# A change to a kernel

A Trainium2 kernel in Tile for eight cores. Each change is traced through the code before it is run; then its result is given, and at the end why.

## The inputs

From the reference program:

~~~python
kernel_name = 'mk_adj_preln_d2_adj_512_f85b59'
def setup_float32(seed: int = 0):
    np.random.seed(seed)
    _w = jnp.asarray
    def _rec_inputs():
        import jax
        import jax.numpy as jnp
        _gk = jax.random.key(0)
        x = -0.0003929 + 0.9999 * jax.random.normal(jax.random.fold_in(_gk, 1), (128, 128, 512), jnp.float32)
        _w = (1.0 + jnp.arange(128, dtype=jnp.float32)) ** -0.5
        _w = _w / _w.mean()
        _pij = jnp.clip(0.0625 * _w[:, None] * _w[None, :], 0.0, 1.0)
        _a = jax.random.uniform(jax.random.fold_in(_gk, 2), (128, 128)) < _pij
        _a = jnp.logical_or(_a, jnp.swapaxes(_a, -1, -2))
        _a = jnp.logical_or(_a, jnp.eye(128, dtype=bool))
        _af = _a.astype(jnp.float32)
        _af = _af * jax.random.uniform(jax.random.fold_in(_gk, 3), (128, 128), jnp.float32, 0.05, 1)
        adj = _af
        return x, adj
    x, adj = _rec_inputs()
    def _L0_gnn_setup():
        import jax, jax.numpy as jnp
        import numpy as np
        B, N, F_IN, F_OUT = (16, 2048, 512, 512)
        key = jax.random.key(0)
        k1, k2, k3 = jax.random.split(key, 3)
        x = jax.random.normal(k1, (B, N, F_IN), dtype=jnp.float32)
        adj = jax.random.uniform(k2, (N, N), dtype=jnp.float32)
        bound = np.sqrt(6.0 / F_OUT)
        weight = jax.random.uniform(k3, (F_IN, F_OUT), dtype=jnp.float32, minval=-bound, maxval=bound)
        bias = jnp.zeros((F_OUT,), dtype=jnp.float32)
        return {'x': x, 'adj': adj, 'weight': weight, 'bias': bias}
    _L0_gnn_all = _L0_gnn_setup()
    _L0_gnn_in = {k: v for k, v in _L0_gnn_all.items() if k in ('weight', 'bias', )}
    del _L0_gnn_all
    def _L1_gnn_setup():
        import jax, jax.numpy as jnp
        import numpy as np
        B, N, D, H = (4, 2048, 512, 8)
        HD = D // H
        key = jax.random.key(0)
        ks = jax.random.split(key, 10)
        x = jax.random.normal(ks[0], (B, N, D), dtype=jnp.float32)
        adj = (jax.random.uniform(ks[1], (N, N)) < 0.1).astype(jnp.float32)
        s = 1.0 / np.sqrt(D)
        Wq = jax.random.normal(ks[2], (D, D), dtype=jnp.float32) * s
        Wk = jax.random.normal(ks[3], (D, D), dtype=jnp.float32) * s
        Wv = jax.random.normal(ks[4], (D, D), dtype=jnp.float32) * s
        Wo = jax.random.normal(ks[5], (D, D), dtype=jnp.float32) * s
        bq = jnp.zeros((D,), jnp.float32)
        bk = jnp.zeros((D,), jnp.float32)
        bv = jnp.zeros((D,), jnp.float32)
        bo = jnp.zeros((D,), jnp.float32)
        return {'x': x, 'adj': adj, 'Wq': Wq, 'bq': bq, 'Wk': Wk, 'bk': bk, 'Wv': Wv, 'bv': bv, 'Wo': Wo, 'bo': bo}
    _L1_gnn_all = _L1_gnn_setup()
    _L1_gnn_in = {k: v for k, v in _L1_gnn_all.items() if k in ('Wq', 'bq', 'Wk', 'bk', 'Wv', 'bv', 'Wo', 'bo', )}
    del _L1_gnn_all
    return {
        "x": x,
        "adj": adj,
        "L0_gnn_weight": _L0_gnn_in["weight"],
        "L0_gnn_bias": _L0_gnn_in["bias"],
        "L1_gnn_Wq": _L1_gnn_in["Wq"],
        "L1_gnn_bq": _L1_gnn_in["bq"],
        "L1_gnn_Wk": _L1_gnn_in["Wk"],
        "L1_gnn_bk": _L1_gnn_in["bk"],
        "L1_gnn_Wv": _L1_gnn_in["Wv"],
        "L1_gnn_bv": _L1_gnn_in["bv"],
        "L1_gnn_Wo": _L1_gnn_in["Wo"],
        "L1_gnn_bo": _L1_gnn_in["bo"],
    }
def setup_inputs():
    return {k: jnp.asarray(v).astype(jnp.bfloat16) for k, v in setup_float32(0).items()}
~~~

## The kernel

This version passes the check below.

~~~python
import heapq
from concourse import mybir
from concourse.libnrt import (
    PhysicalAddress,
    get_dma_mask_from_physical,
    logical_to_physical_core_id,
)
from concourse.masks import make_identity
F32 = mybir.dt.float32
BF16 = mybir.dt.bfloat16
ALU = mybir.AluOpType
ACTF = mybir.ActivationFunctionType
POOL = mybir.EngineType.Pool
ENGINES = {
    mybir.EngineType.PE, mybir.EngineType.DVE, mybir.EngineType.Activation, POOL,
}
NC = 8
B, N, D, H, HD = 128, 128, 512, 8, 64
NB = B // NC
C = D // 128
EPS = 1e-5
GROUPS = (2,) * 8
NV = 8
ND = 6
BUFS = dict(tr=2, o=1, x1c=8)
X = dict(
    x=[2.9, 5.0] + [7.5] * 2 + [10.5] * 4 + [14.0] * 4 + [16.0] * 4,
    at=4.7, b0=3.0, w0=4.8, wq=6.8, wk=9.0, wv=10.5, wo=13.0,
)
PE_, DVE_, ACT_, PL_ = "PE", "DVE", "ACT", "PL"
LAT_X = 0.22
LAT_SELF = {PE_: 0.0, DVE_: 0.13, ACT_: 0.13, PL_: 0.10}
class Plan:
    def __init__(self, bufs):
        self.bufs = bufs
        self.ops = {}
        self.users = {}
    def op(self, key, engines, deps=(), alloc=(), use=(), ready=0.0, due=None):
        self.ops[key] = dict(
            eng=engines, deps=list(deps), alloc=list(alloc), use=list(use) + list(alloc),
            ready=ready, due=due,
        )
        for u in self.ops[key]["use"]:
            self.users.setdefault(u, set()).add(key)
    def run(self):
        ops = self.ops
        succ = {k: [] for k in ops}
        for k, o in ops.items():
            for d in o["deps"]:
                succ[d].append(k)
        due = {}
        def get_due(k):
            st = [k]
            while st:
                k = st[-1]
                if k in due:
                    st.pop()
                    continue
                todo = [s for s in succ[k] if s not in due]
                if todo:
                    st.extend(todo)
                    continue
                o = ops[k]
                v = o["due"] if o["due"] is not None else 1e9
                for s in succ[k]:
                    v = min(v, due[s] - LAT_X)
                due[k] = v - min(o["eng"].values())
                st.pop()
        for k in ops:
            get_due(k)
        engs = [PE_, ACT_, DVE_, PL_]
        free_at = dict.fromkeys(engs, 0.0)
        end, where = {}, {}
        left = {u: set(s) for u, s in self.users.items()}
        freed = {}
        rot = {t: [] for t in self.bufs}
        pend = {e: [] for e in engs}
        for k in sorted(ops, key=lambda k: due[k]):
            for e in ops[k]["eng"]:
                pend[e].append(k)
        out = []
        t = 0.0
        n = len(ops)
        events = [0.0]
        seen = {0.0}
        def push(x):
            x = round(x, 4)
            if x not in seen:
                seen.add(x)
                heapq.heappush(events, x)
        for o in ops.values():
            if o["ready"]:
                push(o["ready"])
        while len(out) < n:
            if not events:
                stuck = [k for k in sorted(ops, key=lambda k: due[k]) if k not in where][:12]
                raise RuntimeError(f"plan is stuck at {t}: {stuck}")
            t = heapq.heappop(events)
            for e in engs:
                if free_at[e] > t + 1e-9:
                    continue
                for k in pend[e]:
                    o = ops[k]
                    if o["ready"] > t + 1e-9:
                        continue
                    ok = True
                    for d in o["deps"]:
                        if d not in end:
                            ok = False
                            break
                        lat = LAT_SELF[e] if where[d] == e else LAT_X
                        if end[d] + lat > t + 1e-6:
                            push(end[d] + lat)
                            ok = False
                            break
                    if not ok:
                        continue
                    for tag, inst in o["alloc"]:
                        r = rot[tag]
                        i = len(r) - self.bufs[tag]
                        if i >= 0:
                            f = freed.get((tag, r[i]))
                            if f is None or f + LAT_X > t + 1e-6:
                                if f is not None:
                                    push(f + LAT_X)
                                ok = False
                                break
                    if not ok:
                        continue
                    for tag, inst in o["alloc"]:
                        rot[tag].append(inst)
                    d = o["eng"][e]
                    where[k] = e
                    end[k] = t + d
                    free_at[e] = t + d
                    push(t + d)
                    for u in o["use"]:
                        left[u].discard(k)
                        freed_t = max(t + d, freed.get(("x",) + u, 0))
                        freed[("x",) + u] = freed_t
                        if not left[u]:
                            freed[u] = freed_t
                    out.append((t, len(out), e, k))
                    for ee in o["eng"]:
                        pend[ee].remove(k)
                    break
        self.end, self.where, self.due = end, where, due
        self.span = max(end.values())
        return [(e, k, t) for t, _, e, k in sorted(out)]
def build(GROUPS, P=7.4, BUFS=None, X=None, flex=True):
    bufs = dict(mm=3, tr=1, s0=1, s1=1, o=2, h1=2, ar=2, xb=2, ahT=2, x1=4, h2=2, x1c=11,
                h2T=2, qT=2, kT=2, t=8, pr=4, pT=4, on=2, oT=2, y=4)
    bufs.update(BUFS or {})
    for i in range(8):
        bufs[f"vt{i}"] = 1
    p = Plan(bufs)
    NB = sum(GROUPS)
    where, first = {}, []
    for k, n in enumerate(GROUPS):
        first.append(len(where))
        for bb in range(n):
            where[len(where)] = (k, bb)
    C, H = 4, 8
    xarr = X["x"]
    def evac(a, d):
        return {ACT_: a, DVE_: d} if flex else {ACT_: a}
    p.op(("at",), {DVE_: 0.3}, ready=X["at"])
    p.op(("cbc",), {PE_: 1.3}, ready=X["wo"], alloc=[("mm", "cbc")])
    p.op(("cbce",), {ACT_: 0.48}, deps=[("cbc",)], use=[("mm", "cbc")])
    for j in range(NB):
        k, bb = where[j]
        f, n = first[k], GROUPS[k]
        p.op(("bs1", j), {DVE_: 0.6}, ready=xarr[j])
        p.op(("ba1", j), {DVE_: 0.07}, deps=[("bs1", j)])
        p.op(("h1", j), {DVE_: 0.26}, deps=[("ba1", j)], alloc=[("h1", j)])
        p.op(("rs1", j), {PL_: 0.78}, deps=[("ba1", j)])
        p.op(("ar", j), {PL_: 0.34}, deps=[("rs1", j), ("at",)], alloc=[("ar", j)])
        p.op(("xb", j), {PL_: 1.1}, ready=max(xarr[j], X["b0"]), alloc=[("xb", j)])
        p.op(("ah", j), {PE_: 0.27}, deps=[("h1", j), ("ar", j)],
             alloc=[("mm", ("ah", j))], use=[("h1", j), ("ar", j)])
        p.op(("ahe", j), evac(0.48, 0.6), deps=[("ah", j)], alloc=[("ahT", j)],
             use=[("mm", ("ah", j))])
        p.op(("w0", j), {PE_: 1.05}, deps=[("ahe", j)], ready=X["w0"],
             alloc=[("mm", ("w0", j))], use=[("ahT", j)])
        p.op(("x1", j), {DVE_: 0.6}, deps=[("w0", j), ("xb", j)], alloc=[("x1", j)],
             use=[("mm", ("w0", j)), ("xb", j)])
        p.op(("bs2", j), {DVE_: 0.6}, deps=[("x1", j)], use=[("x1", j)])
        p.op(("ba2", j), {DVE_: 0.07}, deps=[("bs2", j)])
        p.op(("rs2", j), {PL_: 0.78}, deps=[("ba2", j)])
        p.op(("h2", j), {DVE_: 0.32}, deps=[("rs2", j), ("ba2", j)], alloc=[("h2", j)],
             use=[("x1", j)])
        p.op(("x1c", j), {PL_: 1.1}, deps=[("x1", j), ("cbce",)], alloc=[("x1c", j)],
             use=[("x1", j)])
        p.op(("ht", j), {PE_: 0.27}, deps=[("h2", j)], alloc=[("tr", ("ht", j))],
             use=[("h2", j)])
        p.op(("hte", j), evac(0.48, 0.6),
             deps=[("ht", j)] + ([("hte", f)] if bb else []),
             alloc=[] if bb else [("h2T", k)], use=[("tr", ("ht", j)), ("h2T", k)])
        p.op(("v", j), {PE_: 1.05}, deps=[("hte", j)], ready=X["wv"],
             alloc=[("mm", ("v", j))], use=[("h2T", k)])
        p.op(("ve", j), evac(0.48, 0.6), deps=[("v", j)], alloc=[(f"vt{j % 8}", j)],
             use=[("mm", ("v", j))])
    for k, n in enumerate(GROUPS):
        js = range(first[k], first[k] + n)
        for oc in range(C):
            for w in range(2):
                u = (k, w, oc)
                p.op(("qk",) + u, {PE_: 0.263 * n}, deps=[("hte", j) for j in js],
                     ready=X[("wq", "wk")[w]], alloc=[("mm", ("qk",) + u)], use=[("h2T", k)])
                tag = ("qT", "kT")[w]
                p.op(("qke",) + u, evac(0.145 + 0.107 * n, 0.13 + 0.133 * n),
                     deps=[("qk",) + u] + ([("qke", k, w, 0)] if oc else []),
                     alloc=[] if oc else [(tag, k)],
                     use=[("mm", ("qk",) + u), (tag, k)])
    for b in range(NB):
        k, bb = where[b]
        p.op(("s", b), {PE_: 0.4}, deps=[("qke", k, w, oc) for w in range(2) for oc in range(C)],
             alloc=[("s0", b), ("s1", b)], use=[("qT", k), ("kT", k)])
        for n in range(H):
            p.op(("mx", b, n), {DVE_: 0.21}, deps=[("s", b)], alloc=[("t", (b, n))],
                 use=[(f"s{n // 4}", b)])
            g = n // 4
            lead = n % 4 == 0
            p.op(("ex", b, n), {ACT_: 0.29},
                 deps=[("mx", b, n)] + ([] if lead else [("ex", b, g * 4)]),
                 alloc=[("pr", (b, g))] if lead else [], use=[("t", (b, n)), ("pr", (b, g))])
        for g in range(2):
            p.op(("pt", b, g), {PE_: 0.27}, deps=[("ex", b, g * 4 + i) for i in range(4)],
                 alloc=[("tr", ("pt", b, g))], use=[("pr", (b, g))])
            p.op(("pte", b, g), evac(0.48, 0.6), deps=[("pt", b, g)], alloc=[("pT", (b, g))],
                 use=[("tr", ("pt", b, g))])
            p.op(("pv", b, g), {PE_: 0.15}, deps=[("pte", b, g), ("ve", b)],
                 alloc=[("o", (b, g))], use=[("pT", (b, g)), (f"vt{b % 8}", b)])
            p.op(("rec", b, g), {DVE_: 0.09}, deps=[("pv", b, g)], use=[("o", (b, g))])
            p.op(("mul", b, g), {DVE_: 0.34},
                 deps=[("rec", b, g)] + ([("mul", b, 0)] if g else []),
                 alloc=[] if g else [("on", b)], use=[("o", (b, g)), ("on", b)])
        p.op(("ot", b), {PE_: 0.27}, deps=[("mul", b, 0), ("mul", b, 1)],
             alloc=[("tr", ("ot", b))], use=[("on", b)])
        p.op(("ote", b), evac(0.48, 0.6), deps=[("ot", b)], alloc=[("oT", b)],
             use=[("tr", ("ot", b))])
        p.op(("wo", b), {PE_: 1.05}, deps=[("ote", b), ("cbce",)], alloc=[("mm", ("wo", b))],
             use=[("oT", b)])
        p.op(("y", b), {DVE_: 0.6}, deps=[("wo", b), ("x1c", b)], alloc=[("y", b)],
             use=[("mm", ("wo", b)), ("x1c", b)], due=b * P)
        p.op(("ship", b), {PL_: 0.4}, deps=[("y", b)], use=[("y", b)], due=b * P + 1)
    return p
def input_shard_spec():
    return {"x": (("core_a", "core_b", "hbm"), None, None)}
def kernel(tc, ins, outs):
    nc = tc.nc
    out = outs[0]
    pid = nc.sync.partition_id()
    is0 = pid == 0
    plan = build(GROUPS, P=3, BUFS=BUFS, X=X)
    order = plan.run()
    bufs = plan.bufs
    where, first = {}, []
    for k, n in enumerate(GROUPS):
        first.append(len(where))
        for bb in range(n):
            where[len(where)] = (k, bb)
    def w_view(name):
        return ins[name][:, :].rearrange("(c p) o -> p c o", p=128)
    with (
        tc.sbuf_pool(name="const", bufs=1) as const,
        tc.sbuf_pool(name="recvp", bufs=1) as recvp,
        tc.sbuf_pool(name="xp", bufs=1) as xp,
        tc.sbuf_pool(name="work", bufs=2) as work,
        tc.sbuf_pool(name="small", bufs=8) as small,
        tc.psum_pool(name="psum", bufs=1) as psum,
    ):
        recv = [
            nc.dram_tensor(f"recv{b}", [NC - 1, 128, D], BF16).ap()
            if b < ND
            else recvp.tile([128, NC - 1, D], BF16, name=f"recv{b}")[:]
            for b in range(NB)
        ]
        adj = const.tile([128, 128], BF16, name="adj")
        nc.sync.dma_start(out=adj[:], in_=ins["adj"][:, :])
        xs = {}
        def load_x(b, n):
            t = xp.tile([128, n, D], BF16, name=f"x{b}")
            nc.sync.dma_start(
                out=t[:], in_=ins["x"][b : b + n, :, :].rearrange("b n d -> n b d")
            )
            for k in range(n):
                xs[b + k] = t[:, k, :]
        wt = {}
        def load_w(key, name, eng):
            wt[key] = const.tile([128, C, D], BF16, name=key)
            eng.dma_start(out=wt[key][:], in_=w_view(name))
        load_x(0, 1)
        b0bc = const.tile([128, D], BF16, name="b0bc")
        nc.sync.dma_start(
            out=b0bc[:], in_=ins["L0_gnn_bias"][None, :].to_broadcast((128, D))
        )
        load_w("w0", "L0_gnn_weight", nc.sync)
        load_x(1, 1)
        load_w("wq", "L1_gnn_Wq", nc.sync)
        load_x(2, 2)
        load_w("wk", "L1_gnn_Wk", nc.sync)
        load_w("wv", "L1_gnn_Wv", nc.sync)
        borow = const.tile([1, D], BF16, name="borow")
        nc.scalar.dma_start(out=borow[:], in_=ins["L1_gnn_bo"][None, :])
        colb = const.tile([128, 3, C], BF16, name="colb")
        with nc.allow_non_contiguous_dma(reason="three 512-element bias columns"):
            for j, nm in enumerate(("L1_gnn_bq", "L1_gnn_bk", "L1_gnn_bv")):
                nc.scalar.dma_start(
                    out=colb[:, j, :], in_=ins[nm].rearrange("(c p) -> p c", p=128)
                )
        load_x(4, 4)
        load_w("wo", "L1_gnn_Wo", nc.sync)
        load_x(8, 4)
        load_x(12, 4)
        identf = const.tile([128, 128], F32, name="identf")
        make_identity(nc, identf[:])
        mhalf = const.tile([128, 4], F32, name="mhalf")
        nc.vector.memset(mhalf[:], -0.5)
        ones1 = const.tile([1, 128], BF16, name="ones1")
        nc.vector.memset(ones1[:], 1.0)
        warm = const.tile([1, 1], F32, name="warm")
        nc.scalar.activation(warm[:], mhalf[0:1, 0:1], ACTF.Exp)
        colf = const.tile([128, 3, C], F32, name="colf")
        deg = const.tile([128, 1], F32, name="deg")
        nc.vector.reduce_sum(deg[:], adj[:], axis=mybir.AxisListType.X)
        degc = const.tile([128, 1], F32, name="degc")
        nc.vector.tensor_scalar_max(degc[:], deg[:], 1e-37)
        dis0 = const.tile([128, 1], F32, name="dis0")
        nc.gpsimd.tensor_tensor(dis0[:], degc[:], mhalf[:, 0:1], ALU.pow)
        gt = const.tile([128, 1], F32, name="gt")
        nc.vector.tensor_scalar(gt[:], deg[:], 0.0, None, ALU.is_gt)
        bias8 = const.tile([128, 128], F32, name="bias8")
        om = const.tile([128, 128], F32, name="om")
        nc.vector.tensor_scalar(om[:], adj[:], -1.0, 1.0, ALU.mult, ALU.add)
        nc.vector.tensor_scalar(bias8[:], om[:], -1.0e9, 8.0, ALU.mult, ALU.mult)
        dis = const.tile([128, 1], F32, name="dis")
        nc.vector.tensor_mul(dis[:], dis0[:], gt[:])
        an = const.tile([128, 128], F32, name="an")
        nc.vector.tensor_scalar(an[:], adj[:], dis[:], None, ALU.mult)
        ident = const.tile([128, 128], BF16, name="ident")
        nc.vector.tensor_copy(ident[:], identf[:])
        cbc = const.tile([128, D], F32, name="cbc")
        vts = [const.tile([128, H, HD + 1], BF16, name=f"v{i}") for i in range(NV)]
        for v in vts:
            nc.gpsimd.memset(v[:, :, HD : HD + 1], 1.0)
        def mm(shape, name):
            return psum.tile(shape, F32, name=name, tag="mm", bufs=bufs["mm"])
        def trt(name):
            return psum.tile([128, C, 128], BF16, name=name, tag="tr", bufs=bufs["tr"])
        def sb(name, shape, dt=BF16):
            return work.tile(shape, dt, name=name, bufs=bufs[name])
        T = {}
        def copy(eng, dst, src):
            if eng == ACT_:
                nc.scalar.copy(dst, src)
            else:
                nc.vector.tensor_copy(dst, src)
        def rstd(mv):
            ve = small.tile([128, 1], F32, name="ve")
            nc.gpsimd.tensor_scalar_add(ve[:], mv[:, 1:2], EPS)
            rs = small.tile([128, 1], F32, name="rs")
            nc.gpsimd.tensor_tensor(rs[:], ve[:], mhalf[:, 0:1], ALU.pow)
            return rs
        def f_at(eng):
            atp = mm([128, 128], "atp")
            nc.tensor.transpose(atp[:], an[:], identf[:])
            T["at"] = const.tile([128, 128], F32, name="at")
            nc.vector.tensor_scalar(T["at"][:], atp[:], dis[:], None, ALU.mult)
        def f_cbc(eng):
            nc.vector.tensor_copy(colf[:], colb[:])
            bvb = const.tile([128, C, 128], BF16, name="bvb")
            nc.vector.tensor_copy(
                bvb[:], colb[:, 2, :].unsqueeze(2).to_broadcast((128, C, 128))
            )
            cp = T["cp"] = mm([128, D], "cp")
            for c in range(C):
                nc.tensor.matmul(
                    cp[:], lhsT=bvb[:, c, :], rhs=wt["wo"][:, c, :], start=c == 0, stop=False
                )
            nc.tensor.matmul(cp[:], lhsT=ones1[:], rhs=borow[:], start=False, stop=True)
        def f_cbce(eng):
            nc.scalar.copy(cbc[:], T.pop("cp")[:])
        def f_bs(eng, src, key):
            st = T["st", key] = small.tile([128, 6], F32, name="st")
            nc.vector.bn_stats(st[:], src)
        def f_ba(eng, key):
            mv = T["mv", key] = small.tile([128, 2], F32, name="mv")
            nc.vector.bn_aggr(mv[:], T.pop(("st", key))[:])
        def f_bs1(eng, j):
            f_bs(eng, xs[j], (1, j))
        def f_ba1(eng, j):
            f_ba(eng, (1, j))
        def f_bs2(eng, j):
            f_bs(eng, T["x1", j][:], (2, j))
        def f_ba2(eng, j):
            f_ba(eng, (2, j))
        def f_h1(eng, j):
            h1 = T["h1", j] = sb("h1", [128, D])
            nc.vector.tensor_scalar(
                h1[:], xs[j], T["mv", (1, j)][:, 0:1], 0.0, ALU.subtract, ALU.max
            )
        def f_rs1(eng, j):
            T["rs", (1, j)] = rstd(T["mv", (1, j)])
        def f_rs2(eng, j):
            T["rs", (2, j)] = rstd(T["mv", (2, j)])
        def f_ar(eng, j):
            ar = T["ar", j] = sb("ar", [128, 128])
            nc.gpsimd.tensor_scalar(
                ar[:], T["at"][:], T.pop(("rs", (1, j)))[:], 1.0, ALU.mult, ALU.mult
            )
        def f_xb(eng, j):
            xb = T["xb", j] = sb("xb", [128, D], F32)
            nc.gpsimd.tensor_tensor(xb[:], xs[j], b0bc[:], ALU.add)
        def f_ah(eng, j):
            h1, ar = T.pop(("h1", j)), T.pop(("ar", j))
            ahp = T["ahp", j] = mm([128, C, 128], "ahp")
            for c in range(C):
                nc.tensor.matmul(
                    ahp[:, c, :], lhsT=h1[:, c * 128 : (c + 1) * 128], rhs=ar[:],
                    start=True, stop=True,
                )
        def f_ahe(eng, j):
            ahT = T["ahT", j] = sb("ahT", [128, C, 128])
            copy(eng, ahT[:], T.pop(("ahp", j))[:])
        def f_w0(eng, j):
            ahT = T.pop(("ahT", j))
            x1p = T["x1p", j] = mm([128, D], "x1p")
            for c in range(C):
                nc.tensor.matmul(
                    x1p[:], lhsT=ahT[:, c, :], rhs=wt["w0"][:, c, :],
                    start=c == 0, stop=c == C - 1,
                )
        def f_x1(eng, j):
            x1 = T["x1", j] = sb("x1", [128, D])
            nc.vector.tensor_add(x1[:], T.pop(("x1p", j))[:], T.pop(("xb", j))[:])
        def f_h2(eng, j):
            mv, rs = T.pop(("mv", (2, j))), T.pop(("rs", (2, j)))
            h2 = T["h2", j] = sb("h2", [128, D])
            nc.vector.tensor_scalar(
                h2[:], T["x1", j][:], mv[:, 0:1], rs[:], ALU.subtract, ALU.mult
            )
        def f_x1c(eng, j):
            x1c = T["x1c", j] = sb("x1c", [128, D], F32)
            nc.gpsimd.tensor_tensor(x1c[:], T["x1", j][:], cbc[:], ALU.add)
        def f_ht(eng, j):
            h2 = T.pop(("h2", j))
            htp = T["htp", j] = trt("htp")
            for c in range(C):
                nc.tensor.transpose(
                    htp[:, c, :], h2[:, c * 128 : (c + 1) * 128], ident[:]
                )
        GW = max(GROUPS) * 128
        def f_hte(eng, j):
            k, bb = where[j]
            if bb == 0:
                T["h2T", k] = sb("h2T", [128, C, GW])
            dst = T["h2T", k][:, :, bb * 128 : (bb + 1) * 128]
            if eng == ACT_:
                nc.scalar.activation(dst, T.pop(("htp", j))[:], ACTF.Relu)
            else:
                nc.vector.tensor_scalar_max(dst, T.pop(("htp", j))[:], 0.0)
        def f_qk(eng, k, which, oc):
            key = ("wq", "wk")[which]
            n = GROUPS[k] * 128
            h2T = T["h2T", k]
            p = T["qkp", k, which, oc] = mm([128, n], "qkp")
            for c in range(C):
                nc.tensor.matmul(
                    p[:], lhsT=wt[key][:, c, oc * 128 : (oc + 1) * 128], rhs=h2T[:, c, 0:n],
                    start=c == 0, stop=c == C - 1,
                )
        def f_qke(eng, k, which, oc):
            tag = ("qT", "kT")[which]
            n = GROUPS[k] * 128
            if oc == 0:
                T[tag, k] = sb(tag, [128, C, GW])
            dst, p = T[tag, k][:, oc, 0:n], T.pop(("qkp", k, which, oc))
            bias = colf[:, which, oc : oc + 1]
            if eng == ACT_:
                nc.scalar.activation(dst, p[:], ACTF.Identity, bias=bias)
            else:
                nc.vector.tensor_scalar(dst, p[:], bias, None, ALU.add)
        def f_v(eng, b):
            k, bb = where[b]
            p = T["vp", b] = mm([128, H, HD], "vp")
            for c in range(C):
                nc.tensor.matmul(
                    p[:].rearrange("p h d -> p (h d)"),
                    lhsT=T["h2T", k][:, c, bb * 128 : (bb + 1) * 128], rhs=wt["wv"][:, c, :],
                    start=c == 0, stop=c == C - 1,
                )
        def f_ve(eng, b):
            copy(eng, vts[b % NV][:, :, 0:HD], T.pop(("vp", b))[:])
        def f_s(eng, b):
            k, bb = where[b]
            qT, kT = T["qT", k], T["kT", k]
            tok = slice(bb * 128, (bb + 1) * 128)
            sp = T["sp", b] = [
                psum.tile([128, C, 128], F32, name=f"sp{par}", tag=f"s{par}", bufs=bufs["s0"])
                for par in range(2)
            ]
            for oc in range(C):
                for par in range(2):
                    half = slice(par * 64, par * 64 + 64)
                    nc.tensor.matmul(
                        sp[par][:, oc, :], lhsT=qT[half, oc, tok], rhs=kT[half, oc, tok],
                        start=True, stop=True,
                    )
        def f_mx(eng, b, n):
            par, oc = n // 4, n % 4
            t = T["t", b, n] = sb("t", [128, 128], F32)
            nm = T["nm", b, n] = small.tile([128, 1], F32, name="nm", bufs=16)
            nc.vector.tensor_tensor_reduce(
                out=t[:], in0=T["sp", b][par][:, oc, :], in1=bias8[:], scale=-0.125,
                scalar=3.0e38, op0=ALU.add, op1=ALU.min, accum_out=nm[:],
            )
        def f_ex(eng, b, n):
            par, oc = n // 4, n % 4
            if oc == 0:
                T["pr", b, par] = sb("pr", [128, 4, 128])
            nc.scalar.activation(
                T["pr", b, par][:, oc, :], T.pop(("t", b, n))[:], ACTF.Exp,
                bias=T.pop(("nm", b, n))[:], scale=-1.0,
            )
        def f_pt(eng, b, g):
            pr = T.pop(("pr", b, g))
            ptp = T["ptp", b, g] = trt("ptp")
            for i in range(4):
                nc.tensor.transpose(ptp[:, i, :], pr[:, i, :], ident[:])
        def f_pte(eng, b, g):
            pT = T["pT", b, g] = sb("pT", [128, 4, 128])
            copy(eng, pT[:], T.pop(("ptp", b, g))[:])
        def f_pv(eng, b, g):
            pT, vt = T.pop(("pT", b, g)), vts[b % NV]
            op = T["op", b, g] = psum.tile(
                [128, 4, HD + 1], F32, name="op", tag="o", bufs=bufs["o"]
            )
            for i in range(4):
                nc.tensor.matmul(
                    op[:, i, :], lhsT=pT[:, i, :], rhs=vt[:, 2 * i + g, :],
                    start=True, stop=True,
                )
        def f_rec(eng, b, g):
            rec = T["rec", b, g] = small.tile([128, 4, 1], F32, name="rec")
            nc.vector.reciprocal(rec[:], T["op", b, g][:, :, HD : HD + 1])
        def f_mul(eng, b, g):
            if g == 0:
                T["on", b] = sb("on", [128, 4, 2, HD])
            nc.vector.tensor_mul(
                T["on", b][:, :, g, :], T.pop(("op", b, g))[:, :, 0:HD],
                T.pop(("rec", b, g))[:].to_broadcast((128, 4, HD)),
            )
        def f_ot(eng, b):
            onf = T.pop(("on", b))[:].rearrange("p h g d -> p (h g d)")
            otp = T["otp", b] = trt("otp")
            for c in range(C):
                nc.tensor.transpose(otp[:, c, :], onf[:, c * 128 : (c + 1) * 128], ident[:])
        def f_ote(eng, b):
            oT = T["oT", b] = sb("oT", [128, C, 128])
            copy(eng, oT[:], T.pop(("otp", b))[:])
        def f_wo(eng, b):
            oT = T.pop(("oT", b))
            yp = T["yp", b] = mm([128, D], "yp")
            for c in range(C):
                nc.tensor.matmul(
                    yp[:], lhsT=oT[:, c, :], rhs=wt["wo"][:, c, :],
                    start=c == 0, stop=c == C - 1,
                )
        def f_y(eng, b):
            y = T["y", b] = sb("y", [128, D])
            nc.vector.tensor_add(y[:], T.pop(("yp", b))[:], T.pop(("x1c", b))[:])
            nc.sync.dma_start(out=out[b, :, :], in_=y[:], cond=is0)
        def f_ship(eng, b):
            y = T.pop(("y", b))
            for arm in tc.SwitchCoreId([POOL], n=128):
                rank = arm.logical % NC
                root_phys = logical_to_physical_core_id(arm.logical - rank, arm.node_id_4)
                root = PhysicalAddress.from_phys(root_phys, arm.node_id_4)
                if rank == 0:
                    if b == 0:
                        cc.wait_entry_barrier(synchronizes=[])
                    total = 0
                    for r in range(1, NC):
                        src = logical_to_physical_core_id(arm.logical + r, arm.node_id_4)
                        total += bin(get_dma_mask_from_physical(src, root_phys)).count("1")
                    cc.wait_inc(cc.sems[b], total, acquire=[recv[b]])
                else:
                    cc.remote_dma(
                        recv[b][rank - 1, :, :] if b < ND else recv[b][:, rank - 1, :],
                        y[:], remote_sem=cc.sems[b],
                        pid=root.pnc, routing_id=root.rid,
                        dma_engine_mask=get_dma_mask_from_physical(arm.pa.phys, root_phys),
                    )
            pat = "(r b) n d -> b r n d" if b < ND else "(r b) n d -> b n r d"
            ov = out[:, :, :].rearrange(pat, r=NC)[b]
            nc.sync.dma_start(
                out=ov[1:NC, :, :] if b < ND else ov[:, 1:NC, :], in_=recv[b], cond=is0
            )
        emit = {k[2:]: f for k, f in locals().items() if k.startswith("f_")}
        with tc.collective(
            replica_groups=[list(range(NC))], shared_outs=recv, sems=NB,
        ) as cc, tc.manual_schedule(engines=ENGINES):
            for eng, key, _ in order:
                emit[key[0]](eng, *key[1:])
~~~

## The check

Each version is built for the chip and then run in the instruction-level simulator with its race detector on. The run must end, and the outputs must be finite and agree with the reference within bounds. A version can fail by a data race, a semaphore race, a deadlock, NaN or inf, wrong values, a read of memory that it has not written, or a refusal by the build. The simulator fills memory that was never written with NaN and refuses most reads of bytes that still belong to an earlier tile. Tile gives a tile its slot at its first write; tiles of one tag take their slots in the order in which the code first writes them, while other ready work may be reordered; a deadlock over slots is found when the kernel is built.

## Change 1, to the kernel above

~~~diff
--- before.py
+++ after.py
@@ -19,14 +19,14 @@
 NB = B // NC
 C = D // 128
 EPS = 1e-5
-GROUPS = (2,) * 8
+GROUPS = (2, 2, 2, 2, 2, 2, 2, 2)
 NV = 8
-ND = 6
-BUFS = dict(tr=2, o=1, x1c=8)
-X = dict(
-    x=[2.9, 5.0] + [7.5] * 2 + [10.5] * 4 + [14.0] * 4 + [16.0] * 4,
-    at=4.7, b0=3.0, w0=4.8, wq=6.8, wk=9.0, wv=10.5, wo=13.0,
-)
+ND = 8
+BUFS = dict(tr=2, o=1)
+WARM = 8
+PACE = 4
+BIAS = {}
+X = {'x': [2.95, 3.3, 7.6, 7.6, 12.8, 12.8, 12.8, 12.8, 16.0, 16.0, 16.0, 16.0, 17.7, 17.7, 17.7, 17.7], 'adj': 2.3, 'b0': 5.25, 'w0': 4.9, 'wq': 6.8, 'wk': 9.2, 'colb': 9.7, 'wv': 11.2, 'wo': 14.5, 'bv': 14.8}
 PE_, DVE_, ACT_, PL_ = "PE", "DVE", "ACT", "PL"
 LAT_X = 0.22
 LAT_SELF = {PE_: 0.0, DVE_: 0.13, ACT_: 0.13, PL_: 0.10}
@@ -35,6 +35,7 @@
         self.bufs = bufs
         self.ops = {}
         self.users = {}
+        self.bias = {}
     def op(self, key, engines, deps=(), alloc=(), use=(), ready=0.0, due=None):
         self.ops[key] = dict(
             eng=engines, deps=list(deps), alloc=list(alloc), use=list(use) + list(alloc),
@@ -69,6 +70,8 @@
         for k in ops:
             get_due(k)
         engs = [PE_, ACT_, DVE_, PL_]
+        for k in ops:
+            due[k] += self.bias.get(k[0], 0.0)
         free_at = dict.fromkeys(engs, 0.0)
         end, where = {}, {}
         left = {u: set(s) for u, s in self.users.items()}
@@ -147,13 +150,14 @@
         self.end, self.where, self.due = end, where, due
         self.span = max(end.values())
         return [(e, k, t) for t, _, e, k in sorted(out)]
-def build(GROUPS, P=7.4, BUFS=None, X=None, flex=True):
+def build(GROUPS, P=7.4, BUFS=None, X=None, flex=True, BIAS=None):
     bufs = dict(mm=3, tr=1, s0=1, s1=1, o=2, h1=2, ar=2, xb=2, ahT=2, x1=4, h2=2, x1c=11,
                 h2T=2, qT=2, kT=2, t=8, pr=4, pT=4, on=2, oT=2, y=4)
     bufs.update(BUFS or {})
     for i in range(8):
         bufs[f"vt{i}"] = 1
     p = Plan(bufs)
+    p.bias = BIAS or {}
     NB = sum(GROUPS)
     where, first = {}, []
     for k, n in enumerate(GROUPS):
@@ -164,8 +168,19 @@
     xarr = X["x"]
     def evac(a, d):
         return {ACT_: a, DVE_: d} if flex else {ACT_: a}
-    p.op(("at",), {DVE_: 0.3}, ready=X["at"])
-    p.op(("cbc",), {PE_: 1.3}, ready=X["wo"], alloc=[("mm", "cbc")])
+    p.op(("deg",), {DVE_: 0.2}, ready=X["adj"])
+    p.op(("degc",), {DVE_: 0.07}, deps=[("deg",)])
+    p.op(("dpow",), {PL_: 0.51}, deps=[("degc",)])
+    p.op(("dgt",), {DVE_: 0.07}, deps=[("deg",)])
+    p.op(("dis",), {DVE_: 0.07}, deps=[("dpow",), ("dgt",)])
+    p.op(("an",), {DVE_: 0.2}, deps=[("dis",)])
+    p.op(("atp",), {PE_: 0.21}, deps=[("an",)], alloc=[("mm", "atp")])
+    p.op(("at",), {DVE_: 0.26}, deps=[("atp",)], use=[("mm", "atp")])
+    p.op(("b8",), {DVE_: 0.28}, ready=X["adj"])
+    p.op(("ident",), {DVE_: 0.14}, ready=2.4)
+    p.op(("colf",), {DVE_: 0.07}, ready=X["colb"])
+    p.op(("bvb",), {DVE_: 0.34}, ready=X["bv"])
+    p.op(("cbc",), {PE_: 1.3}, ready=X["wo"], deps=[("bvb",)], alloc=[("mm", "cbc")])
     p.op(("cbce",), {ACT_: 0.48}, deps=[("cbc",)], use=[("mm", "cbc")])
     for j in range(NB):
         k, bb = where[j]
@@ -175,7 +190,8 @@
         p.op(("h1", j), {DVE_: 0.26}, deps=[("ba1", j)], alloc=[("h1", j)])
         p.op(("rs1", j), {PL_: 0.78}, deps=[("ba1", j)])
         p.op(("ar", j), {PL_: 0.34}, deps=[("rs1", j), ("at",)], alloc=[("ar", j)])
-        p.op(("xb", j), {PL_: 1.1}, ready=max(xarr[j], X["b0"]), alloc=[("xb", j)])
+        p.op(("xb", j), {PL_: 1.1}, deps=[("ar", j)], ready=max(xarr[j], X["b0"]),
+             alloc=[("xb", j)])
         p.op(("ah", j), {PE_: 0.27}, deps=[("h1", j), ("ar", j)],
              alloc=[("mm", ("ah", j))], use=[("h1", j), ("ar", j)])
         p.op(("ahe", j), evac(0.48, 0.6), deps=[("ah", j)], alloc=[("ahT", j)],
@@ -191,9 +207,9 @@
              use=[("x1", j)])
         p.op(("x1c", j), {PL_: 1.1}, deps=[("x1", j), ("cbce",)], alloc=[("x1c", j)],
              use=[("x1", j)])
-        p.op(("ht", j), {PE_: 0.27}, deps=[("h2", j)], alloc=[("tr", ("ht", j))],
+        p.op(("ht", j), {PE_: 0.27}, deps=[("h2", j), ("ident",)], alloc=[("tr", ("ht", j))],
              use=[("h2", j)])
-        p.op(("hte", j), evac(0.48, 0.6),
+        p.op(("hte", j), evac(0.48, 0.34),
              deps=[("ht", j)] + ([("hte", f)] if bb else []),
              alloc=[] if bb else [("h2T", k)], use=[("tr", ("ht", j)), ("h2T", k)])
         p.op(("v", j), {PE_: 1.05}, deps=[("hte", j)], ready=X["wv"],
@@ -209,7 +225,7 @@
                      ready=X[("wq", "wk")[w]], alloc=[("mm", ("qk",) + u)], use=[("h2T", k)])
                 tag = ("qT", "kT")[w]
                 p.op(("qke",) + u, evac(0.145 + 0.107 * n, 0.13 + 0.133 * n),
-                     deps=[("qk",) + u] + ([("qke", k, w, 0)] if oc else []),
+                     deps=[("qk",) + u, ("colf",)] + ([("qke", k, w, 0)] if oc else []),
                      alloc=[] if oc else [(tag, k)],
                      use=[("mm", ("qk",) + u), (tag, k)])
     for b in range(NB):
@@ -217,7 +233,7 @@
         p.op(("s", b), {PE_: 0.4}, deps=[("qke", k, w, oc) for w in range(2) for oc in range(C)],
              alloc=[("s0", b), ("s1", b)], use=[("qT", k), ("kT", k)])
         for n in range(H):
-            p.op(("mx", b, n), {DVE_: 0.21}, deps=[("s", b)], alloc=[("t", (b, n))],
+            p.op(("mx", b, n), {DVE_: 0.21}, deps=[("s", b), ("b8",)], alloc=[("t", (b, n))],
                  use=[(f"s{n // 4}", b)])
             g = n // 4
             lead = n % 4 == 0
@@ -227,7 +243,7 @@
         for g in range(2):
             p.op(("pt", b, g), {PE_: 0.27}, deps=[("ex", b, g * 4 + i) for i in range(4)],
                  alloc=[("tr", ("pt", b, g))], use=[("pr", (b, g))])
-            p.op(("pte", b, g), evac(0.48, 0.6), deps=[("pt", b, g)], alloc=[("pT", (b, g))],
+            p.op(("pte", b, g), evac(0.48, 0.34), deps=[("pt", b, g)], alloc=[("pT", (b, g))],
                  use=[("tr", ("pt", b, g))])
             p.op(("pv", b, g), {PE_: 0.15}, deps=[("pte", b, g), ("ve", b)],
                  alloc=[("o", (b, g))], use=[("pT", (b, g)), (f"vt{b % 8}", b)])
@@ -237,7 +253,7 @@
                  alloc=[] if g else [("on", b)], use=[("o", (b, g)), ("on", b)])
         p.op(("ot", b), {PE_: 0.27}, deps=[("mul", b, 0), ("mul", b, 1)],
              alloc=[("tr", ("ot", b))], use=[("on", b)])
-        p.op(("ote", b), evac(0.48, 0.6), deps=[("ot", b)], alloc=[("oT", b)],
+        p.op(("ote", b), evac(0.48, 0.34), deps=[("ot", b)], alloc=[("oT", b)],
              use=[("tr", ("ot", b))])
         p.op(("wo", b), {PE_: 1.05}, deps=[("ote", b), ("cbce",)], alloc=[("mm", ("wo", b))],
              use=[("oT", b)])
@@ -252,7 +268,7 @@
     out = outs[0]
     pid = nc.sync.partition_id()
     is0 = pid == 0
-    plan = build(GROUPS, P=3, BUFS=BUFS, X=X)
+    plan = build(GROUPS, P=PACE, BUFS=BUFS, X=X, BIAS=BIAS)
     order = plan.run()
     bufs = plan.bufs
     where, first = {}, []
@@ -267,7 +283,7 @@
         tc.sbuf_pool(name="recvp", bufs=1) as recvp,
         tc.sbuf_pool(name="xp", bufs=1) as xp,
         tc.sbuf_pool(name="work", bufs=2) as work,
-        tc.sbuf_pool(name="small", bufs=8) as small,
+        tc.sbuf_pool(name="small", bufs=32) as small,
         tc.psum_pool(name="psum", bufs=1) as psum,
     ):
         recv = [
@@ -279,38 +295,41 @@
         adj = const.tile([128, 128], BF16, name="adj")
         nc.sync.dma_start(out=adj[:], in_=ins["adj"][:, :])
         xs = {}
-        def load_x(b, n):
+        def load_x(b, n, eng=nc.sync):
             t = xp.tile([128, n, D], BF16, name=f"x{b}")
-            nc.sync.dma_start(
+            eng.dma_start(
                 out=t[:], in_=ins["x"][b : b + n, :, :].rearrange("b n d -> n b d")
             )
             for k in range(n):
                 xs[b + k] = t[:, k, :]
         wt = {}
-        def load_w(key, name, eng):
+        def load_w(key, name, eng=nc.sync):
             wt[key] = const.tile([128, C, D], BF16, name=key)
             eng.dma_start(out=wt[key][:], in_=w_view(name))
-        load_x(0, 1)
+        def load_col(j, name):
+            with nc.allow_non_contiguous_dma(reason="a 512-element bias column"):
+                nc.sync.dma_start(
+                    out=colb[:, j, :], in_=ins[name].rearrange("(c p) -> p c", p=128)
+                )
+        colb = const.tile([128, 3, C], BF16, name="colb")
         b0bc = const.tile([128, D], BF16, name="b0bc")
+        borow = const.tile([1, D], BF16, name="borow")
+        load_x(0, 1, nc.scalar)
+        load_x(1, 1)
+        load_w("w0", "L0_gnn_weight", nc.scalar)
         nc.sync.dma_start(
             out=b0bc[:], in_=ins["L0_gnn_bias"][None, :].to_broadcast((128, D))
         )
-        load_w("w0", "L0_gnn_weight", nc.sync)
-        load_x(1, 1)
-        load_w("wq", "L1_gnn_Wq", nc.sync)
+        load_w("wq", "L1_gnn_Wq", nc.scalar)
         load_x(2, 2)
-        load_w("wk", "L1_gnn_Wk", nc.sync)
-        load_w("wv", "L1_gnn_Wv", nc.sync)
-        borow = const.tile([1, D], BF16, name="borow")
-        nc.scalar.dma_start(out=borow[:], in_=ins["L1_gnn_bo"][None, :])
-        colb = const.tile([128, 3, C], BF16, name="colb")
-        with nc.allow_non_contiguous_dma(reason="three 512-element bias columns"):
-            for j, nm in enumerate(("L1_gnn_bq", "L1_gnn_bk", "L1_gnn_bv")):
-                nc.scalar.dma_start(
-                    out=colb[:, j, :], in_=ins[nm].rearrange("(c p) -> p c", p=128)
-                )
+        load_w("wk", "L1_gnn_Wk")
+        load_col(0, "L1_gnn_bq")
+        load_col(1, "L1_gnn_bk")
+        load_w("wv", "L1_gnn_Wv")
         load_x(4, 4)
-        load_w("wo", "L1_gnn_Wo", nc.sync)
+        load_w("wo", "L1_gnn_Wo")
+        nc.sync.dma_start(out=borow[:], in_=ins["L1_gnn_bo"][None, :])
+        load_col(2, "L1_gnn_bv")
         load_x(8, 4)
         load_x(12, 4)
         identf = const.tile([128, 128], F32, name="identf")
@@ -319,27 +338,18 @@
         nc.vector.memset(mhalf[:], -0.5)
         ones1 = const.tile([1, 128], BF16, name="ones1")
         nc.vector.memset(ones1[:], 1.0)
+        junk = const.tile([128, D], BF16, name="junk")
+        nc.vector.memset(junk[:], 1.0)
         warm = const.tile([1, 1], F32, name="warm")
         nc.scalar.activation(warm[:], mhalf[0:1, 0:1], ACTF.Exp)
         colf = const.tile([128, 3, C], F32, name="colf")
-        deg = const.tile([128, 1], F32, name="deg")
-        nc.vector.reduce_sum(deg[:], adj[:], axis=mybir.AxisListType.X)
-        degc = const.tile([128, 1], F32, name="degc")
-        nc.vector.tensor_scalar_max(degc[:], deg[:], 1e-37)
-        dis0 = const.tile([128, 1], F32, name="dis0")
-        nc.gpsimd.tensor_tensor(dis0[:], degc[:], mhalf[:, 0:1], ALU.pow)
-        gt = const.tile([128, 1], F32, name="gt")
-        nc.vector.tensor_scalar(gt[:], deg[:], 0.0, None, ALU.is_gt)
-        bias8 = const.tile([128, 128], F32, name="bias8")
-        om = const.tile([128, 128], F32, name="om")
-        nc.vector.tensor_scalar(om[:], adj[:], -1.0, 1.0, ALU.mult, ALU.add)
-        nc.vector.tensor_scalar(bias8[:], om[:], -1.0e9, 8.0, ALU.mult, ALU.mult)
-        dis = const.tile([128, 1], F32, name="dis")
-        nc.vector.tensor_mul(dis[:], dis0[:], gt[:])
-        an = const.tile([128, 128], F32, name="an")
-        nc.vector.tensor_scalar(an[:], adj[:], dis[:], None, ALU.mult)
+        deg, degc, gt, dis0, dis = (
+            const.tile([128, 1], F32, name=n) for n in ("deg", "degc", "gt", "dis0", "dis")
+        )
+        an, at, om, bias8 = (
+            const.tile([128, 128], F32, name=n) for n in ("an", "at", "om", "bias8")
+        )
         ident = const.tile([128, 128], BF16, name="ident")
-        nc.vector.tensor_copy(ident[:], identf[:])
         cbc = const.tile([128, D], F32, name="cbc")
         vts = [const.tile([128, H, HD + 1], BF16, name=f"v{i}") for i in range(NV)]
         for v in vts:
@@ -362,17 +372,40 @@
             rs = small.tile([128, 1], F32, name="rs")
             nc.gpsimd.tensor_tensor(rs[:], ve[:], mhalf[:, 0:1], ALU.pow)
             return rs
+        wp = mm([128, D], "wp")
+        for _ in range(WARM):
+            nc.tensor.matmul(wp[:], lhsT=junk[:, 0:128], rhs=junk[:], start=True, stop=True)
+        def f_deg(eng):
+            nc.vector.reduce_sum(deg[:], adj[:], axis=mybir.AxisListType.X)
+        def f_degc(eng):
+            nc.vector.tensor_scalar_max(degc[:], deg[:], 1e-37)
+        def f_dpow(eng):
+            nc.gpsimd.tensor_tensor(dis0[:], degc[:], mhalf[:, 0:1], ALU.pow)
+        def f_dgt(eng):
+            nc.vector.tensor_scalar(gt[:], deg[:], 0.0, None, ALU.is_gt)
+        def f_dis(eng):
+            nc.vector.tensor_mul(dis[:], dis0[:], gt[:])
+        def f_an(eng):
+            nc.vector.tensor_scalar(an[:], adj[:], dis[:], None, ALU.mult)
+        def f_atp(eng):
+            atp = T["atp"] = mm([128, 128], "atp")
+            nc.tensor.transpose(atp[:], an[:], identf[:])
         def f_at(eng):
-            atp = mm([128, 128], "atp")
-            nc.tensor.transpose(atp[:], an[:], identf[:])
-            T["at"] = const.tile([128, 128], F32, name="at")
-            nc.vector.tensor_scalar(T["at"][:], atp[:], dis[:], None, ALU.mult)
+            nc.vector.tensor_scalar(at[:], T.pop("atp")[:], dis[:], None, ALU.mult)
+        def f_b8(eng):
+            nc.vector.tensor_scalar(om[:], adj[:], -1.0, 1.0, ALU.mult, ALU.add)
+            nc.vector.tensor_scalar(bias8[:], om[:], -1.0e9, 8.0, ALU.mult, ALU.mult)
+        def f_ident(eng):
+            nc.vector.tensor_copy(ident[:], identf[:])
+        def f_colf(eng):
+            nc.vector.tensor_copy(colf[:, 0:2, :], colb[:, 0:2, :])
+        def f_bvb(eng):
+            T["bvb"] = const.tile([128, C, 128], BF16, name="bvb")
+            nc.vector.tensor_copy(
+                T["bvb"][:], colb[:, 2, :].unsqueeze(2).to_broadcast((128, C, 128))
+            )
         def f_cbc(eng):
-            nc.vector.tensor_copy(colf[:], colb[:])
-            bvb = const.tile([128, C, 128], BF16, name="bvb")
-            nc.vector.tensor_copy(
-                bvb[:], colb[:, 2, :].unsqueeze(2).to_broadcast((128, C, 128))
-            )
+            bvb = T["bvb"]
             cp = T["cp"] = mm([128, D], "cp")
             for c in range(C):
                 nc.tensor.matmul(
@@ -407,7 +440,7 @@
         def f_ar(eng, j):
             ar = T["ar", j] = sb("ar", [128, 128])
             nc.gpsimd.tensor_scalar(
-                ar[:], T["at"][:], T.pop(("rs", (1, j)))[:], 1.0, ALU.mult, ALU.mult
+                ar[:], at[:], T.pop(("rs", (1, j)))[:], 1.0, ALU.mult, ALU.mult
             )
         def f_xb(eng, j):
             xb = T["xb", j] = sb("xb", [128, D], F32)
~~~

### Trace

1. The diff in order.
- Constants: `GROUPS` is spelled out with the same value. `ND` goes 6→8, so `recv6` and `recv7` move from SBUF to DRAM. `BUFS` drops `x1c=8`, so x1c falls back to 11. `WARM`, `PACE` and `BIAS` are new, and `X` has new times and keys.
- `Plan`: adds `bias` to `due`.
- `build`: the single `at` op becomes deg, degc, dpow, dgt, dis, an, atp, at. New ops are b8, ident, colf and bvb. xb waits on ar, and some costs change.
- Pools: `small` goes 8→32.
- Loads: reordered over the sync and scalar queues.
- Setup: a `junk` tile, and eight matmuls into `wp` (tag mm). The setup arithmetic moves into `f_` functions.
- `f_ar` reads the const tile `at`.

2. Do all plan keys have functions and times? The keys deg, degc, dpow, dgt, dis, an, atp, at, b8, ident, colf, bvb each have an `f_` definition that takes only `eng`, which fits `emit[key[0]](eng, *key[1:])`. The keys read from `X` are x, adj, b0, w0, wq, wk, colb, wv, wo, bv, and all exist. `x` has 1+1+2+4+4+4 = 16 entries. `BIAS or {}` is empty, so `due` is unchanged. This closes.

3. Is every moved write emitted before its first read? The plan places an op only after its deps have ended, so emission follows deps.
- `degc` needs deg. `dis0` (dpow) needs degc, and `mhalf` is set earlier. `dis` needs dpow and dgt.
- `an` needs dis, `atp` needs an, and `at` needs atp. `identf` is made in setup.
- `ar` lists `("at",)`, so `at[:]` is written.
- `mx` lists `("b8",)`, and `f_b8` writes om before bias8.
- `ht` lists `("ident",)`. pt(b) and ot(b) reach ident through ex, mx, s, qke, hte and ht.
- `qke` lists `("colf",)`, and cbc lists `("bvb",)`.

4. `f_colf` writes only `colf[:, 0:2, :]`. Is slice 2 read? The sole reader is `colf[:, which, oc : oc + 1]` with `which` 0 or 1. The bv column goes from `colb[:, 2, :]` straight into bvb. `load_col(2, ...)` is called in setup, before `f_bvb`. `load_col` looks up `colb` when called, and the tile exists by then. No byte is read unwritten.

5. Loads. `load_x(0, 1, nc.scalar)`, w0 and wq are plain copies on the ACT queue. The others go on SP. The Trainium skill says a plain copy may be issued from SP or ACT, and that only the completion semaphore orders a dependent access. Each load has its own destination region and Tile tracks its readers. There is no cast and no transpose, so this is legal.

6. `wp`. The operands are `junk[:, 0:128]` and `junk[:]`, bf16, both covered by the memset. The output is [128,512] F32 = 2048 bytes, one bank. All eight matmuls use `start=True`, so each overwrites, and nothing reads the result. PE keeps matmuls in program order, so the repeated writes are ordered. `wp` takes the first mm slot outside the plan. With slots 0,1,2, wp has slot 0, plan tiles 0 and 1 have slots 1 and 2, and plan tile 2 reuses slot 0. It waits only for the warm matmuls, which wait on one memset. No cycle arises. Later groups start with `start=True`, so has_written bits left by wp do not leak into sums.

7. PSUM: mm 3 + tr 2 + s0 1 + s1 1 + o 1 = 8 banks, as the tags give. `atp` was already an mm tile.

8. SBUF. recv: 8×7168 = 57344, against 71680 before. x1c rises by 3×2048 = 6144. junk adds 1024. In `small`, st, mv, ve, rs and rec gain 24 slots each of 24+8+4+4+16 = 56 bytes, or 1344 unpadded. At 32 bytes a slot the gain is 3840, giving a net of about −3300 bytes. Padding to 128 bytes per slot would make the gain 15360, a net of about +8200. Full total: consts about 34 KB, x 16384, recv 57344, work 70144 and small at most about 22.5 KB come to about 200,000 against the about 208 KiB the skill gives as usable. It fits.

9. Do unmodelled small tags cause a slot cycle? st, mv, ve and rs are each taken 2×16 = 32 times, and rec 16×2 = 32. With 32 slots none is reused. nm has 16 slots, taken at mx and released at ex, as t is with 8 slots in the plan. t binds first. This closes.

10. Can the plan itself get stuck? The suspicious loop is x1 (4 slots), freed by x1c, which needs cbce, which needs an mm slot. If w0(4), w0(5) and w0(6) held all three mm slots while x1(4) waited for x1(0), cbc could never start. x[4] is ready at 12.8. bs1 ends at 13.4 at the earliest, ba1 about 13.6, and rs1 runs to about 14.6. ar(4) ends about 15.04, ah follows at about 15.26, ahe ends near 16.2, and w0(4) starts about 16.4. bvb is ready at 14.8, and its due time stems from y(0) and x1c(0), so DVE picks it ahead of batch 4 work. It ends by about 15.7 even behind a 0.6 op, so cbc may start near 16. On PE cbc also has the earlier due, so it takes the next mm slot before three w0 tiles can gather. Earlier mm holders (w0(0..3), ah, qk, v) drain into free x1, ahT, qT, kT and vt slots. Times are approximate, but the margin is about two further w0 tiles.

11. Other rotations. v(8) and v(9) wait for vt slots freed by pv(0), pv(1). h2T has two slots, so group 4 starts only after group 2's qk are done. pv(0) therefore needs no further mm tile. xb now follows ar(j), and xb(j) is released by x1(j), whose w0(j) has an earlier due than w0(j+2). With 11 slots x1c is looser than before. No cycle appears. Each engine follows the plan's order, which is itself a feasible timetable for the modelled tags.

12. `ND=8`. Batches 6 and 7 take the DRAM branch in all four places: allocation `[NC - 1, 128, D]`, `recv[b][rank - 1, :, :]`, pattern `b r n d`, and `ov[1:NC, :, :]`. Shapes are [7,128,512] on both sides. Each b keeps its own `cc.sems[b]`, with `acquire=[recv[b]]` before the sync DMA reads it. The last batch, 15, still uses the SBUF form. No semaphore is shared and no region is aliased.

13. Values. The moved lines keep their formulas. The `at` operand of ar is the same fp32 tile in content, `cbc` uses the same bvb, and the warm result is unused.

14. Weighing. The riskiest new access is the `wp` tile in the mm rotation, closed by its matmuls depending only on `nc.vector.memset(junk[:], 1.0)`. Next is the plan's x1/cbc loop, closed by cbc's early due and by x[4] arriving at 12.8. A small doubt remains because the greedy planner was followed only at its tight spots. The forecast is a pass.

Verdict before the run: it passes the check (chance of passing: 88 in 100).

### Result

The version passed the check.

## Why change 1 passed

A near version deadlocked:

~~~text
concourse.bass_interp.DeadlockException: Deadlock detected!
Tile mv_1063 (needed by I-1064, InstBNStatsAggregate from kernel.py::422) is waiting for a slot of tag 'mv' (without tag= or offset=, a tile's tag is its name) of pool 'small' (bufs=8); all of that tag's slots are held by mv_489, mv_495, mv_512, mv_747, mv_762, mv_775, mv_815, mv_827.
If the tiles on a line above must be live at the same time, raise bufs= for their tag or give some of them another tag.
Core 0, ins I-1066, InstTensorTensor from kernel.py::605 deadlocked waiting for instruction I-1064, InstBNStatsAggregate from kernel.py::422 to start in instruction I-1066
[cut]
~~~

From that version to this one:

~~~diff
--- before.py
+++ after.py
@@ -22,5 +22,5 @@
 GROUPS = (2, 2, 2, 2, 2, 2, 2, 2)
 NV = 8
-ND = 6
+ND = 8
 BUFS = dict(tr=2, o=1)
 WARM = 8
@@ -152,5 +152,5 @@
         return [(e, k, t) for t, _, e, k in sorted(out)]
 def build(GROUPS, P=7.4, BUFS=None, X=None, flex=True, BIAS=None):
-    bufs = dict(mm=3, tr=1, s0=1, s1=1, o=2, h1=2, ar=2, xb=2, ahT=2, x1=4, h2=2, x1c=8,
+    bufs = dict(mm=3, tr=1, s0=1, s1=1, o=2, h1=2, ar=2, xb=2, ahT=2, x1=4, h2=2, x1c=11,
                 h2T=2, qT=2, kT=2, t=8, pr=4, pT=4, on=2, oT=2, y=4)
     bufs.update(BUFS or {})
@@ -284,5 +284,5 @@
         tc.sbuf_pool(name="xp", bufs=1) as xp,
         tc.sbuf_pool(name="work", bufs=2) as work,
-        tc.sbuf_pool(name="small", bufs=8) as small,
+        tc.sbuf_pool(name="small", bufs=32) as small,
         tc.psum_pool(name="psum", bufs=1) as psum,
     ):
~~~

The weakest place is the rotation that `Plan` does not model. `bufs` has no entry for the `small` tags st, mv, ve, rs and rec. The planner may therefore place `("ba1", j)` with no slot test, while the last readers of an mv tile (`h1` and `rs1`, or `rs2` and `h2`) come later in the engine orders that `tc.manual_schedule` emits.

The near version shows what follows. Tile `mv_1063`, needed by a bn_aggr, waits for a slot of tag 'mv' in pool 'small' (bufs=8), and eight earlier mv tiles hold every slot. I-1066 then waits for I-1064 to start. That some holder's release sits behind the blocked bn_aggr is likely; the shown lines do not name the pair.

The line that prevents it is `tc.sbuf_pool(name="small", bufs=32)`. `f_ba` runs for (1, j) and (2, j) over 16 batches, which makes 32 mv tiles; st, ve, rs and rec also come to 32 each, so none ever waits. nm keeps `bufs=16`, and the planned `t=8` has the same writer and last reader.

The older passing kernel also had bufs=8. Only its order, from other times, deps and P=3, kept the rotation from deadlock; no line there enforced it. The rule is the code's slot count, confirmed by the message.

The trace in hindsight. Step 9 decided it: 2×16 = 32 tiles for each of st, mv, ve and rs, 16×2 for rec, against 32 slots, so no reuse. The tag mv is the one on which the near version stopped. A recount corrects two details. Step 8 puts the consts at about 34 KB; five weights (20480), eight v tiles (8320) and the rest come to about 38 KB, so the total is about 205,000, still below about 208 KiB. Step 11 names v(8) and v(9), but in the plan it is ve(8) and ve(9) that take the vt slots, each while v's mm tile is held; its conclusion stands. These figures recount as given: recv 57344 against 71680, work 70144, PSUM 8 banks, and step 10's 15.04 for ar(4). Step 14 ranked `wp` and the x1/cbc loop as the riskiest and left out the small tags, the place where the near version broke. Step 10 rested on approximate times, and the pass settles that doubt for this build. The SBUF fit is settled too, and the eight DRAM receive buffers in the simulator only; no chip was run.

To carry over. When a change alters the order of a planned manual schedule, list the tile tags that the planner does not model, and check that each has as many slots as tiles it takes or that a modelled tag with the same lifetime binds first.
